# A change to a kernel

A Trainium2 kernel in raw Bass. Each change is traced through the code before it is run; then its result is given, and at the end why.

## The inputs

From the reference program:

~~~python
kernel_name = 'mk_xattn_ffn_d2_seqx_r8_960f4d'
~~~

The reference program's inputs, by name, type and shape:

~~~text
x: float32 [16, 128, 128]
ctx_1024: float32 [16, 77, 128]
L0_xattn_Wq: float32 [128, 128]
L0_xattn_bq: float32 [128]
L0_xattn_Wk: float32 [128, 128]
L0_xattn_bk: float32 [128]
L0_xattn_Wv: float32 [128, 128]
L0_xattn_bv: float32 [128]
L0_xattn_Wo: float32 [128, 128]
L0_xattn_bo: float32 [128]
L0_ffn_wqkv: float32 [2, 128, 1536]
L0_ffn_q_scale: float32 [2, 64]
L0_ffn_k_scale: float32 [2, 64]
L0_ffn_wo: float32 [2, 512, 128]
L0_ffn_ln_g: float32 [2, 128]
L0_ffn_ln_b: float32 [2, 128]
L0_ffn_w1: float32 [2, 128, 682]
L0_ffn_b1: float32 [2, 682]
L0_ffn_w2: float32 [2, 341, 128]
L0_ffn_b2: float32 [2, 128]
L1_xattn_Wq_c: float32 [128, 128]
L1_xattn_bq_c: float32 [128]
L1_xattn_Wk_s: float32 [128, 128]
L1_xattn_bk_s: float32 [128]
L1_xattn_Wv_s: float32 [128, 128]
L1_xattn_bv_s: float32 [128]
L1_xattn_Wq_s: float32 [128, 128]
L1_xattn_bq_s: float32 [128]
L1_xattn_Wk_c: float32 [128, 128]
L1_xattn_bk_c: float32 [128]
L1_xattn_Wv_c: float32 [128, 128]
L1_xattn_bv_c: float32 [128]
L1_xattn_Wg: float32 [128, 256]
L1_xattn_bg: float32 [128]
L1_ffn_w1: float32 [512, 128]
L1_ffn_conv_w: float32 [512, 1, 3]
L1_ffn_conv_b: float32 [512]
L1_ffn_w2: float32 [128, 512]
~~~

## The kernel

This version passes the check below. Parts that the changes do not touch are left out, as marked.

~~~python
from contextlib import ExitStack
import numpy as np
import concourse.bass as bass
from concourse import mybir
F32 = mybir.dt.float32
BF16 = mybir.dt.bfloat16
ALU = mybir.AluOpType
ACT = mybir.ActivationFunctionType
AX = mybir.AxisListType
B, T, D, S = 16, 128, 128, 77
NB = 4
NG = B // NB
LAYERS, HEADS, DH = 2, 8, 64
HALF = HEADS // 2
INNER = HEADS * DH
HID = 341
HT = (128, 128, HID - 256)
DHID = 512
TOPK = int(2 * np.log(T))
MAGIC = 1.5 * 2.0 ** 23
NEG = -1.0e30
LN_EPS = 1e-5
CORR_SCALE = 1.0 / np.sqrt(D)
NBANKS = 8
CONST_COLS = {}
def constant_array():
# ... lines 27 to 32 left out
    dft = np.concatenate([cosines, sines], axis=1)
# ... lines 34 to 58 left out
    at = 0
# ... lines 60 to 64 left out
CONST_WIDTH = max(b for _, b in CONST_COLS.values())
WEIGHTS = {"corr_w": 4 * 128, "corr_bv": 1, "lngb": 2 * LAYERS, "b1": LAYERS * 6, "cb": 7,
# ... lines 67 to 73 left out
def weight_array(i):
# ... lines 75 to 83 left out
    for l in range(LAYERS):
        for j, rows in enumerate(HT):
            for part in range(2):
                at = part * HID + 128 * j
# ... lines 88 to 94 left out
    cross = ("q_c", "k_s", "v_s", "q_s", "k_c", "v_c", "g")
# ... lines 96 to 109 left out
    def __init__(self, sem, per_group, step=1):
        self.sem, self.per_group, self.step = sem, per_group * step, step
# ... lines 112 to 116 left out
class Chain(Signal):
    def __init__(self, sem, per_group):
        super().__init__(sem, per_group)
        self.n = 0
    def link(self, eng, g, ins):
        self.n += 1
        self.raised_by(ins)
        self.wait(eng, g, self.n)
ATTN_BANKS, FF_BANKS, FINISH_BANKS = 4, 2, 2
PAIRS = NB // 2
# ... lines 127 to 142 left out
        part, _, step = word.rpartition(":")
        name, *numbers = step.split(".")
        yield (part or "attn", name, *(int(n) for n in numbers))
def psum_units(part):
# ... lines 147 to 163 left out
    if part == "ff":
        last = [u for u in units if u[1:3] == (LAYERS - 1, PAIRS - 1)]
# ... lines 166 to 170 left out
class Banks:
    def __init__(self, order, tensors, filled, freed):
        self.tensors, self.filled, self.freed = tensors, filled, freed
        self.at = {name: n for n, name in enumerate(order)}
# ... lines 175 to 185 left out
    def fills(self, name, ins):
        ins.then_inc(self.filled[self.at[name] % self.nbanks], 1)
# ... lines 188 to 193 left out
    def frees(self, name, ins):
        ins.then_inc(self.freed[self.at[name] % self.nbanks], 1)
def xattn_ffn_stack_kernel(nc, x, ctx_in, ctxT_in, consts, weights, rows_in, out):
    stack = ExitStack()
    with stack:
        def sb(name, shape, dt=F32):
            return stack.enter_context(nc.sbuf_tensor(name, shape, dt))
        def sem(name):
            return stack.enter_context(nc.semaphore(name))
        cst = sb("cst", [128, CONST_WIDTH])
        def const(name, rows=128):
            a, b = CONST_COLS[name]
            return cst[0:rows, a:b]
        ident = const("ident")
        ident_b = sb("ident_b", [128, 128], BF16)
        mask_b = sb("mask_b", [128, HALF, 128], BF16)
        ones = sb("ones", [128, 128])
        first = WEIGHT_AT["q2"][1]
        late = sb("late_weights", [128, sum(WEIGHTS.values()) - first])
# ... lines 213 to 216 left out
        corr_w = weight("corr_w").rearrange("p (n o) -> p n o", n=4)
        corr_bv = weight("corr_bv")
        lngb = weight("lngb").rearrange("p (a l) -> p a l", a=2)
        b1 = weight("b1").rearrange("p (l a j) -> p l a j", l=LAYERS, a=2)
        cb = weight("cb")
        cw = weight("cw").rearrange("p (n o) -> p n o", n=8)
        wqkv = weight("wqkv").rearrange("p (l f) -> p l f", l=LAYERS)
        wo = weight("wo").rearrange("p (l a d) -> p l a d", l=LAYERS, a=4)
        w2 = weight("w2").rearrange("p (l a d) -> p l a d", l=LAYERS, a=3)
        corr_rows = sb("corr_rows", [1, 2, 128])
        bv_cols = sb("bv_cols", [128, S])
        wvo = sb("wvo", [128, 128])
        bvo = sb("bvo", [S, 128])
        bias_f = sb("bias_f", [128, 2, 128])
        scales = sb("scales", [128, 2, LAYERS, DH])
        rope = sb("rope", [128, LAYERS, 2, 2, DH])
        w1g = sb("w1g", [128, LAYERS, 2 * HID])
        cbs = sb("cbs", [128, 3])
        qsum = sb("qsum", [128, 2])
        qscale = sb("qscale", [128, 6])
        conv_parts = sb("conv_parts", [1, 3, DHID], BF16)
        conv_b3 = sb("conv_b3", [3, DHID], BF16)
# ... lines 239 to 244 stand in the diff
        top8 = sb("top8", [B, 3, 8])
        corr_e = sb("corr_e", [B, 2, 128])
        corr_s = sb("corr_s", [B, 4])
        delay_w = sb("delay_w", [B, 2, 128])
        x0 = sb("x0", [128, NB, 128])
        hank = sb("hank", [S + 1, NB, 128])
        ctxT = sb("ctxT", [128, NB, S])
        ctxF = sb("ctxF", [128, NB, S])
        vprime = sb("vprime", [S + 1, NB, 128])
# ... lines 254 to 257 left out
        xn = sb("xn", [128, NB, 128])
        y0 = sb("y0", [128, NB, 128])
        y1 = sb("y1", [128, NB, 128])
        stats = sb("stats", [128, NB, 6])
        meanvar = sb("meanvar", [128, NB, 2])
# ... lines 263 to 270 left out
        zn = sb("zn", [128, NB, 128])
        znT = sb("znT", [128, NB, 128])
        pause = sb("pause", [128, 1])
        vareps = sb("vareps", [128, NB])
        rstd = sb("rstd", [128, NB])
        minus_half = sb("minus_half", [128, 2 * HEADS])
        yT = sb("yT", [128, NB, 128])
        sq = sb("sq", [128, 2, 2, INNER])
# ... lines 279 to 282 left out
        t_sin = sb("t_sin", [128, 2, 2, INNER])
        qk = sb("qk", [128, 2, 2, INNER])
# ... lines 285 to 288 left out
        prob = sb("prob", [128, 2, 2, HALF, 128])
        probT = sb("probT", [128, 2, HALF, 128])
        rsum = sb("rsum", [128, 2, HEADS])
        o = sb("o", [128, 2, HEADS, DH])
        oT = sb("oT", [128, 2, 4, 128])
        gel = sb("gel", [128, 3, NB * 128])
        hid = sb("hid", [128, 3, NB * 128])
# ... lines 296 to 299 left out
        silb = sb("silb", [128, 2, DHID], BF16)
        silT = sb("silT", [128, NB, 4, 128], BF16)
        amax2 = sb("amax2", [128, 4, NB])
        def within(tensor, at, shape, dt=F32):
            letters = "abcd"[:len(tensor.shape) - 1]
            flat = tensor[:, :] if len(tensor.shape) == 2 else \
                tensor[tuple([slice(None)] * len(tensor.shape))].rearrange(
                    f"p {' '.join(letters)} -> p ({' '.join(letters)})")
            size = int(np.prod(shape[1:]))
            flat = flat[0:shape[0], at:at + size]
            if len(shape) == 2:
                return flat
# ... lines 312 to 328 stand in the diff
        qcT, kcT, vc, aT = (within(cross, 512 * n, [128, NB, 128]) for n in range(4))
        c2sT, s2cT, gt = (within(gated, 512 * n, [128, NB, 128]) for n in range(3))
# ... lines 331 to 336 stand in the diff
        psum = [stack.enter_context(nc.psum_tensor(f"bank{k}", [128, 512], F32)) for k in range(NBANKS)]
        filled = [sem(f"bank{k}_filled") for k in range(NBANKS)]
        freed = [sem(f"bank{k}_freed") for k in range(NBANKS)]
        at = (0, ATTN_BANKS, ATTN_BANKS + FF_BANKS, NBANKS)
        banks, hbanks, fbanks = (Banks(psum_units(part), psum[a:b], filled[a:b], freed[a:b])
                                 for part, a, b in zip(("attn", "ff", "fin"), at, at[1:]))
        delays = nc.dram_tensor("delay_weights", [B, 2 * 128], F32, kind="Internal").ap()
        w_loaded = sem("weights_loaded")
# ... lines 345 to 353 stand in the diff
        f_norm = sem("search_tokens_normalised")
# ... lines 355 to 362 stand in the diff
        s_exp = sem("delay_exponentials_ready")
        s_delay = sem("delay_weights_ready")
        s_stored = sem("delay_weights_stored")
        x_loaded = Signal(sem("x_loaded"), 1, 16)
        ctx_loaded = Signal(sem("ctx_loaded"), 1, 16)
# ... lines 368 to 371 left out
        hvar_ready = Signal(sem("feed_forward_variance_ready"), LAYERS * PAIRS)
        hrstd_ready = Signal(sem("feed_forward_rstd_ready"), LAYERS * PAIRS)
        gel_ready = Signal(sem("gate_ready"), 3 * LAYERS * PAIRS)
# ... lines 375 to 378 left out
        sq_ready = Signal(sem("squares_ready"), 2 * NB * LAYERS)
        ssq_ready = Signal(sem("square_sums_ready"), NB * LAYERS)
        qk_ready = Signal(sem("qk_ready"), 2 * NB * LAYERS)
        nmax_ready = Signal(sem("score_max_ready"), 2 * NB * LAYERS)
# ... lines 383 to 388 left out
        silq_ready = Signal(sem("quantised_hidden_ready"), NB)
        x3_stored = Signal(sem("result_stored"), 1, 16)
        steps = Chain(sem("vector_steps"), VECTOR_STEPS)
        hsteps = Chain(sem("feed_forward_vector_steps"), 2 * LAYERS * PAIRS)
        fsteps = Chain(sem("second_part_vector_steps"), FINISH_STEPS)
# ... lines 394 to 425 stand in the diff
            def load_tokens(g):
                at_x, at_w = g[0], g[1]
                x_loaded.raised_by(sp.dma_start(
                    x0[:, :, :], bass.AP(x.tensor, at_x, [[D, T], [T * D, NB], [1, D]])))
                hank_loaded.raised_by(sp.dma_start(
                    hank[0:S, :, :], bass.AP(delays.tensor, at_w, [[1, S], [2 * T, NB], [1, T]])))
            def load_context(g, dst, loaded):
                loaded.raised_by(sp.dma_start(
                    dst[:, :, :], bass.AP(ctxT_in.tensor, g[2], [[B * S, D], [S, NB], [1, S]])))
            def addresses(g, hold=lambda v: v):
                return hold(g * (NB * T * D)), hold(g * (NB * 2 * T) + T - S), hold(g * (NB * S))
            def turn(ga, gb, more):
                hold = sp.snap if more and gb is not None else (lambda v: v)
                if gb is not None:
                    out_at = addresses(gb, hold)
                if ga is not None:
# ... lines 442 to 444 left out
                if ga is not None:
                    if more:
                        banks.wait_read(sp, ga, "vprime")
                        load_context(ahead, ctxT, ctx_loaded)
                        banks.wait_read(sp, ga, "agg")
                        load_tokens(ahead)
                    if gb is not None:
                        fbanks.wait_read(sp, gb, "g")
                        load_context(here, ctxF, ctxF_loaded)
                if gb is not None:
# ... lines 455 to 464 stand in the diff
            turn(None, NG - 1, False)
            sp.wait_ge(x3_stored.sem, 16 * (NG + 1))
        @block.gpsimd
# ... lines 468 to 475 stand in the diff
            pool.memset(ones3[:, :], 1.0)
            pool.memset(hank[:, :, :], 1.0)
            pool.memset(vx[:, :, :, :], 1.0)
            pool.memset(hid[:, 2, :], 1.0)
# ... lines 480 to 488 stand in the diff
            def rotated(g, i, part):
                (l, b), p = divmod(i, NB), i % 2
                if part == 0:
                    ssq_ready.wait(pool, g, i + 1)
                    pool_steps.link(pool, g, pool.tensor_tensor(rnorm[:, p, :], ssqc[:, p, :], minus_half[:, :],
                                                                ALU.pow))
                banks.wait_read(pool, g, (("q", "k")[part], l, b))
                pool_steps.link(pool, g, pool.tensor_tensor(t_cos[:, p, part, :], t_cos[:, p, part, :],
                                                            t_sin[:, p, part, :], ALU.add))
                if i >= 2:
                    banks.wait_read(pool, g, (("qT", "kT")[part], i - 2))
                qk_ready.raised_by(pool.tensor_tensor(
                    qk[:, p, part, :].rearrange("p (h d) -> p h d", h=HEADS),
                    t_cos[:, p, part, :].rearrange("p (h d) -> p h d", d=DH),
                    rnorm[:, p, part * HEADS:(part + 1) * HEADS].unsqueeze(2).to_broadcast([128, HEADS, DH]),
                    ALU.mult))
            def with_first_residual(g, l, pair):
                if l == 0:
                    hbanks.wait_read(pool, g, ("down", 0, pair))
                    a, b = 2 * pair, 2 * pair + 2
                    xs_ready.raised_by(pool.tensor_tensor(xs[:, a:b, :], x1[:, a:b, :], y0[:, a:b, :], ALU.add))
# ... lines 510 to 522 left out
            def group_turn(ga, gb):
                pool_steps.n = 0
                for part, name, *args in schedule():
                    before = part == "fin" or part == "ff" and tuple(args[0:2]) == (LAYERS - 1, PAIRS - 1)
                    g = gb if before else ga
                    if g is not None and name in work:
                        work[name](g, *args)
                assert ga is None or pool_steps.n == POOL_STEPS, pool_steps.n
            group_turn(0, None)
            with pool.Fori(0, NG - 1) as g:
                group_turn(g + 1, g)
            group_turn(None, NG - 1)
        @block.vector
        def _(dve):
            def link0(ins):
# ... lines 538 to 549 stand in the diff
                    dve.tensor_tensor(rope[:, l, part, 0, :], table[:, part, 0, :], scales[:, part, l, :],
                                      ALU.mult)
                    dve.tensor_tensor(
                        rope[:, l, part, 1, :].rearrange("p (c d) -> p c d", c=2),
# ... lines 554 to 622 stand in the diff
            link0(dve.match_replace(left[:, 0, :], top8[:, 0, :], corr[:, :], -3.0e38))
            link0(dve.max(top8[:, 1, :], left[:, 0, :]))
            link0(dve.memset(top8[:, 2, :], -3.0e38))
            link0(dve.tensor_copy(top8[:, 2, 0:TOPK - 8], top8[:, 1, 0:TOPK - 8]))
            link0(dve.match_replace(left[:, 1, :], top8[:, 2, :], left[:, 0, :], -3.0e38))
            dve.tensor_scalar(corr_s[:, 0:1], top8[:, 0, 0:1], -1.0, None, ALU.mult).then_inc(s_shift, 1)
            dve.wait_ge(s_exp, 1)
            link0(dve.scalar_tensor_tensor(corr_e[:, 1, :], left[:, 1, :], -2.9e38, corr_e[:, 0, :],
                                           ALU.is_le, ALU.mult))
            link0(dve.tensor_reduce(corr_s[:, 1:2], corr_e[:, 1, :], AX.X, ALU.add))
# ... lines 633 to 638 stand in the diff
                chain.link(dve, g, last)
                dve.memset(pause[:, :], 0.0)
                for b in batches:
                    last = dve.bn_aggr(mv[:, b, :], st[:, b, :])
                chain.link(dve, g, last)
                ready.raised_by(dve.tensor_scalar(ve[:, batches[0]:batches[-1] + 1],
                                                  mv[:, batches[0]:batches[-1] + 1, 1], LN_EPS, None, ALU.add))
            def normalise(g, n, src, dst, mv, rs, rs_ready, batches=range(NB)):
                rs_ready.wait(dve, g, n)
                for b in batches:
                    last = dve.tensor_scalar(dst[:, b, :], src(b), mv[:, b, 0:1], rs[:, b:b + 1],
                                             ALU.subtract, ALU.mult)
                return last
            def context_values(g):
                banks.wait_filled(dve, g, "vprime")
                u = banks["vprime"]
                ins = dve.tensor_tensor(vprime[0:S, :, :], u[0:S, :].rearrange("p (b e) -> p b e", b=NB),
                                        bvo[:, :].unsqueeze(1).to_broadcast([S, NB, 128]), ALU.add)
                banks.frees("vprime", ins)
# ... lines 658 to 710 left out
            def shifted_norm(g, l, pair):
# ... lines 712 to 714 left out
                def src(b):
# ... lines 716 to 727 left out
            def stack_output(g, l, pair):
                name, a, b = ("down", l, pair), 2 * pair, 2 * pair + 2
                hbanks.wait_filled(dve, g, name)
                dst, src = (y0, y1) if l < LAYERS - 1 else (x2, xs)
# ... lines 732 to 734 left out
            def z_moments(g):
                hbanks.wait_read(dve, g, ("down", LAYERS - 1, PAIRS - 1))
# ... lines 737 to 772 left out
            def quantised_tokens(g):
                fsteps.link(dve, g, normalise(g, 2, lambda b: x3[:, b, :], zn, fmeanvar, frstd, frstd_ready))
                fsteps.link(dve, g, dve.tensor_reduce(amax[:, 0, :], zn[:, :, :], AX.X, ALU.max,
                                                     apply_absolute_value=True))
                token_scales(g, amax)
                fsteps.link(dve, g, dve.tensor_scalar(amax[:, 3, :], amax[:, 0, :], 1.0 / 127.0, None, ALU.mult))
                for b in range(NB):
                    last = dve.tensor_scalar(yq[:, b, :], zn[:, b, :], amax[:, 1, b:b + 1], MAGIC,
                                             ALU.mult, ALU.add)
                fsteps.link(dve, g, last)
                for b in range(NB):
                    last = dve.tensor_scalar(yd[:, b, :], yq[:, b, :], MAGIC, amax[:, 3, b:b + 1],
                                             ALU.subtract, ALU.mult)
                yd_ready.raised_by(last)
            def quantised_hidden(g, b):
# ... lines 788 to 790 left out
                fsteps.link(dve, g, dve.tensor_reduce(am[:, 0, :], sil[:, p, :], AX.X, ALU.max,
                                                     apply_absolute_value=True))
                token_scales(g, am)
                fsteps.link(dve, g, dve.tensor_scalar(am[:, 3, :], am[:, 0, :], qscale[:, 4:5], None, ALU.mult))
                fsteps.link(dve, g, dve.tensor_scalar(silq[:, p, :], sil[:, p, :], am[:, 1, :], MAGIC,
                                                     ALU.mult, ALU.add))
                silq_ready.raised_by(dve.tensor_scalar(silb[:, p, :], silq[:, p, :], MAGIC, 127.0,
                                                       ALU.subtract, ALU.min))
            def result(g):
                fbanks.wait_filled(dve, g, "ffn")
                for b in range(NB):
                    last = dve.scalar_tensor_tensor(x3[:, b, :], fbanks["ffn"][:, b * 128:b * 128 + 128],
                                                    amax2[:, 3, b:b + 1], x3[:, b, :], ALU.mult, ALU.add)
                fbanks.frees("ffn", last)
            work = {
                "vprime": context_values, "agg": correlated, "rot": rotary, "sm": largest, "o": outputs,
                "wo": attended, "hs": shifted_norm, "gu": gated_hidden, "down": stack_output,
                "z_moments": z_moments, "zn": cross_tokens,
                "s1": lambda g: largest_scores(g, 0), "s2": lambda g: largest_scores(g, 1),
# ... lines 810 to 820 stand in the diff
                assert gb is None or fsteps.n == FINISH_STEPS, fsteps.n
            group_turn(0, None)
            with dve.Fori(0, NG - 1) as g:
                group_turn(g + 1, g)
# ... lines 825 to 838 stand in the diff
                bk.wait_filled(act, g, name)
                ins = act.activation(dst, bk[name][0:rows, 0:cols], ACT.Copy)
                bk.frees(name, ins)
            def tokens_in(g, l, pair):
# ... lines 843 to 845 left out
                act.activation(yT[0:64, a:b, :].rearrange("p b t -> p (b t)"), u[0:64, 0:256], ACT.Copy)
                ins = act.activation(yT[64:128, a:b, 1:T],
                                     u[64:128, 0:256].rearrange("p (b t) -> p b t", b=2)[:, :, 0:T - 1], ACT.Copy)
                banks.frees(name, ins)
            def squares(g, i):
# ... lines 851 to 853 left out
                for part, name in enumerate(("q", "k")):
                    banks.wait_filled(act, g, (name, l, b))
                    sq_ready.raised_by(act.activation(sq[:, p, part, :], banks[(name, l, b)][:, :], ACT.Square))
                banks.wait_filled(act, g, ("v", l, b))
                ins = act.activation(vx[:, b, :, 0:DH],
                                     banks[("v", l, b)][:, :].rearrange("p (h d) -> p h d", h=HEADS), ACT.Copy)
# ... lines 860 to 919 left out
            work = {
# ... lines 921 to 924 left out
                "ks": lambda g: shifted_copy(g, "ks", ksT, cb[:, 1:2], cols=NB * S),
                "vs": lambda g: copy(g, fbanks, "vs", flat(vs), rows=S),
                "qs": lambda g: shifted_copy(g, "qs", qsT, cbs[:, 1:2], cols=NB * S, scale=CORR_SCALE),
# ... lines 928 to 930 left out
                "p1T": lambda g: copy(g, fbanks, "p1T", flat(p1T), rows=S),
# ... lines 932 to 935 left out
            def group_turn(ga, gb):
                for part, name, *args in schedule():
                    before = part == "fin" or part == "ff" and tuple(args[0:2]) == (LAYERS - 1, PAIRS - 1)
                    g = gb if before else ga
                    if g is not None and name in work:
                        work[name](g, *args)
            group_turn(0, None)
            with act.Fori(0, NG - 1) as g:
                group_turn(g + 1, g)
# ... lines 945 to 990 stand in the diff
                for n, part in enumerate(parts):
                    ins = pe.transpose(u[0:rows, n * width:(n + 1) * width], part,
                                       (ident if idn is None else idn)[0:width, 0:width])
                bk.fills(name, ins)
            def whole(g, bk, name, pairs, rows=128, cols=512, read=()):
                bk.wait_for(pe, g, name, read)
                for n, (lhsT, rhs) in enumerate(pairs):
# ... lines 998 to 1000 left out
            def each(g, bk, name, products, rows=128, width=128, read=()):
                bk.wait_for(pe, g, name, read)
                for m, pairs in enumerate(products):
                    for n, (lhsT, rhs) in enumerate(pairs):
# ... lines 1005 to 1007 left out
            def context_values(g):
                ctx_loaded.wait(pe, g, 1)
                each(g, banks, "vprime", [[(ctxT[:, b, :], wvo[:, :])] for b in range(NB)], rows=S)
# ... lines 1011 to 1057 left out
            def shift_tokens(g, l, pair):
# ... lines 1059 to 1061 left out
                at = CONST_COLS["ident"][0]
# ... lines 1063 to 1069 left out
            def gate_and_up(g, l, pair, j):
# ... lines 1071 to 1073 left out
                for n, part in enumerate((1, 0)):
                    at = part * HID + j * 128
# ... lines 1076 to 1126 left out
            def hidden(g, b):
                whole(g, fbanks, ("h", b), [(ydT[:, b, k:k + T], wc[:, k, :]) for k in range(3)]
                      + [(ones3[:, :], conv_b3[:, :])], read=["dT"])
            def hidden_turned(g, b):
                silq_ready.wait(pe, g, b + 1)
                turn(g, fbanks, ("hqT", b), [silb[:, b % 2, a * 128:a * 128 + 128] for a in range(4)],
                     idn=ident_b, dt=BF16)
            def output(g):
                each(g, fbanks, "ffn", [[(silT[:, b, a, :], q2T[:, a, :]) for a in range(4)] for b in range(NB)],
                     read=[("hqT", b) for b in range(NB)])
            work = {
                "vprime": context_values, "agg": correlated, "yT": tokens_in, "qkv": qkv, "turns": turns,
                "scores": scores, "pT": weights_turned, "o": weighted, "oT": out_turned, "wo": project,
                "hs": shift_tokens, "hT": hidden_in, "gu": gate_and_up, "down": down,
                "zT": tokens_turned, "qc": lambda g: token_features(g, "qc", 0),
                "ks": lambda g: context_features(g, "ks", 1), "vs": context_rows,
                "qs": lambda g: context_features(g, "qs", 3), "kc": lambda g: token_features(g, "kc", 4),
# ... lines 1144 to 1156 stand in the diff
_INS = ['x', 'ctx', 'ctxT', 'constants', 'weights', 'rows']
_OUTS = [((B, T, D), 'float32')]
def kernel(**inputs):
    import numpy as _np
    import concourse.bacc as _bacc
# ... lines 1162 to 1166 left out
    laid = {'x': given['x'], 'ctx': given['ctx_1024'], 'ctxT': given['ctx_1024'][:, ::-1].transpose(2, 0, 1),
            'constants': constant_array(), 'weights': weight_array(given), 'rows': row_array(given)}
    for name in _INS:
        a = _np.ascontiguousarray(laid[name])
        arrays[f"in_{name}_dram"] = a
        args.append(nc.dram_tensor(f"in_{name}_dram", a.shape, _mybir.dt.from_np(a.dtype), kind="ExternalInput").ap())
    for i, (shape, dtype) in enumerate(_OUTS):
        dt = _mybir.dt.from_np(_np.dtype(dtype))
        args.append(nc.dram_tensor(f"out_{i}_dram", shape, dt, kind="ExternalOutput").ap())
# ... lines 1176 to 1178 left out
~~~

## The check

Each version is built for the chip and then run in the instruction-level simulator with its race detector on. The run must end, and the outputs must be finite and agree with the reference within bounds. A version can fail by a data race, a semaphore race, a deadlock, NaN or inf, wrong values, a read of memory that it has not written, or a refusal by the build. The simulator fills memory that was never written with NaN and refuses most reads of bytes that still belong to an earlier tile.

## Change 1, to the kernel above

~~~diff
--- before.py
+++ after.py
@@ -239,6 +239,10 @@
         ones3 = sb("ones3", [3, 128], BF16)
         wc = sb("wc", [128, 3, DHID])
         q2T = sb("q2T", [128, 4, 128], BF16)
+        search_stats = sb("search_stats", [128, B, 6])
+        search_moments = sb("search_moments", [128, B, 2])
+        search_vareps = sb("search_vareps", [128, B])
+        search_rstd = sb("search_rstd", [128, B])
         spec = sb("spec", [128, B])
         corr = sb("corr", [B, 128])
         left = sb("left", [B, 2, 128])
@@ -312,17 +316,9 @@
             letters = "abcd"[:len(shape) - 1]
             return flat.rearrange(f"p ({' '.join(letters)}) -> p {' '.join(letters)}",
                                   **{c: n for c, n in zip(letters, shape[1:])})
-        conv_w = within(sq, 0, [128, 3, DHID])
-        ctx = within(sq, 3 * DHID, [S, NB, 128])
         w1 = within(t_cos, 0, [128, LAYERS, 2 * HID])
-        conv_b = within(gel, 1024, [1, DHID])
-        conv_tmp = within(hid, 0, [1, 2, DHID])
-        q1 = within(t_sin, 0, [128, DHID])
-        q2 = within(t_sin, DHID, [128, DHID])
-        spec_t = within(gel, 0, [128, 2, NB, 128])
-        spec_q = within(prob, 0, [128, NB, 128])
-        spec_k = within(prob, 512, [128, NB, 128])
-        spec_junk = within(prob, 1024, [128, NB, 128])
+        x_all = within(qk, 0, [128, B, 128])
+        ctx_all = within(prob, 0, [S, B, 128])
         cross = sb("cross", [128, 4 * 512])
         gated = sb("gated", [128, 5 * 512])
         attn = sb("attn", [128, 3 * NB * S + 3 * 512])
@@ -331,6 +327,14 @@
         mix = within(gated, 3 * 512, [128, 2, NB, 128])
         ksT, qsT, p1 = (within(attn, NB * S * n, [128, NB, S]) for n in range(3))
         vs, p1T, p2 = (within(attn, 3 * NB * S + 512 * n, [S, NB, 128]) for n in range(3))
+        xn_all = within(cross, 0, [128, B, 128])
+        spec_t = [within(buffer, 1024 * n, [128, 2, NB, 128]) for buffer in (gated, attn) for n in range(2)]
+        spec_q, spec_k = (within(probT, 512 * n, [128, NB, 128]) for n in range(2))
+        spec_product = within(oT, 0, [128, NB, 128])
+        conv_w = within(gated, 0, [128, 3, DHID])
+        q1, q2 = (within(gated, (3 + n) * DHID, [128, DHID]) for n in range(2))
+        conv_b = within(cross, 0, [1, DHID])
+        conv_tmp = within(cross, DHID, [1, 2, DHID])
         yq, yd = (within(gated, 512 * n, [128, NB, 128]) for n in range(2))
         sil = within(cross, 0, [128, 2, DHID])
         silq = within(cross, 1024, [128, 2, DHID])
@@ -345,9 +349,16 @@
         c_loaded = sem("constants_loaded")
         conv_loaded = sem("conv_bias_parts_loaded")
         pool_set = sem("pool_constants_set")
-        prep_pe = sem("prep_products_ready")
+        w1_loaded = sem("ff_weights_loaded")
+        q_loaded = sem("quantised_weights_loaded")
+        late_loaded = sem("late_weights_loaded")
+        prep_pe = sem("set_up_products_ready")
+        prep_sums = sem("magnitude_sums_ready")
+        bv_ready = sem("bv_columns_ready")
+        qsum_ready = sem("magnitude_row_sums_ready")
+        conv_split = sem("conv_bias_split")
+        prep_taken = sem("set_up_products_taken")
         prep_dve = Chain(sem("prep_vector_steps"), 0)
-        prep_act = sem("prep_scalar_steps")
         f_loaded = sem("search_inputs_loaded")
         f_var = sem("search_variance_ready")
         f_rstd = sem("search_rstd_ready")
@@ -355,8 +366,6 @@
         f_spec = sem("search_tokens_transformed")
         f_copied = sem("search_transform_copied")
         f_proj = sem("search_projected")
-        f_taken = sem("search_projection_taken")
-        f_chain = Chain(sem("search_vector_steps"), 4)
         s_spec = sem("spectra_ready")
         s_corr = sem("correlation_ready")
         s_shift = sem("correlation_shift_ready")
@@ -394,32 +403,27 @@
         pool_steps = Chain(sem("pool_steps"), POOL_STEPS)
         block = stack.enter_context(nc.Block())
         weight_loads = [0]
-        prep_steps = []
         @block.sync
         def _(sp):
-            def load(dst, src):
-                sp.dma_start(dst, src).then_inc(w_loaded, 16)
-                weight_loads[0] += 1
-            sp.dma_start(cst[:, :], consts).then_inc(c_loaded, 16)
+            def load(dst, src, loaded=w_loaded):
+                sp.dma_start(dst, src).then_inc(loaded, 16)
+                if loaded is w_loaded:
+                    weight_loads[0] += 1
             def packed(name, last=None):
                 return weights[:, WEIGHT_AT[name][0]:WEIGHT_AT[last or name][1]]
             def row(name):
                 return rows_in[:, ROW_AT[name][0]:ROW_AT[name][1]]
+            load(x_all, x.rearrange("b t d -> t b d"), f_loaded)
+            load(cst[:, :], consts, c_loaded)
             load(early[:, :], packed("corr_w", "cb"))
             load(corr_rows[:, :, :].rearrange("p a n -> p (a n)"), rows_in[:, 0:256])
-            load(scales[:, :, :, :].rearrange("p a l d -> p (a l d)"), row("scales")[0].partition_broadcast(128))
-            load(w1.rearrange("p l f -> p (l f)"), packed("w1"))
-            load(q1, packed("q1"))
-            load(q2, packed("q2"))
-            load(conv_w.rearrange("p k c -> p (k c)"), row("conv_w")[0].partition_broadcast(128))
-            load(conv_b[:, :], row("conv_b"))
+            load(ctx_all, ctx_in.rearrange("b t d -> t b d"), f_loaded)
+            load(w1.rearrange("p l f -> p (l f)"), packed("w1"), w1_loaded)
+            load(scales[:, :, :, :].rearrange("p a l d -> p (a l d)"), row("scales")[0].partition_broadcast(128),
+                 w1_loaded)
             for b in range(NB):
-                load(vprime[S:S + 1, b, :], row("bo"))
-            load(late[:, :], packed("cw", "w2"))
-            with sp.Fori(0, NG) as g:
-                sp.wait_ge(f_spec, g + 1)
-                sp.dma_start(x0[:, :, :], x.rearrange("(g b) t d -> g t b d", b=NB)[g]).then_inc(f_loaded, 16)
-                sp.dma_start(ctx[:, :, :], ctx_in.rearrange("(g b) t d -> g t b d", b=NB)[g]).then_inc(f_loaded, 16)
+                load(vprime[S:S + 1, b, :], row("bo"), late_loaded)
+            load(late[:, :], packed("cw", "w2"), late_loaded)
             sp.wait_ge(s_delay, 1)
             sp.dma_start(delays, delay_w[:, :, :].rearrange("b a t -> b (a t)")).then_inc(s_stored, 16)
             sp.wait_ge(s_stored, 16)
@@ -455,10 +459,18 @@
                     fbanks.wait_read(sp, gb, "ffn")
                     x3_stored.raised_by(sp.dma_start(
                         bass.AP(out.tensor, out_at[0], [[D, T], [T * D, NB], [1, D]]), x3[:, :, :]))
+            sp.wait_ge(pool_set, 1)
             load_tokens(addresses(0))
             load_context(addresses(0), ctxT, ctx_loaded)
             load_context(addresses(0), ctxF, ctxF_loaded)
+            load(q1, packed("q1"), q_loaded)
+            load(q2, packed("q2"), q_loaded)
+            load(conv_w.rearrange("p k c -> p (k c)"), row("conv_w")[0].partition_broadcast(128), q_loaded)
+            load(conv_b[:, :], row("conv_b"), q_loaded)
             turn(0, None, True)
+            sp.wait_ge(conv_split, 1)
+            for n in range(3):
+                sp.dma_start(conv_b3[n:n + 1, :], conv_parts[:, n, :]).then_inc(conv_loaded, 16)
             with sp.Fori(0, NG - 2) as g:
                 turn(g + 1, g, True)
             turn(NG - 1, NG - 2, False)
@@ -468,8 +480,6 @@
         def _(pool):
             for k in range(NBANKS):
                 pool.sem_inc(freed[k], 1)
-            pool.sem_inc(f_spec, 1)
-            pool.sem_inc(s_spec, 1)
             pool.sem_inc(x3_stored.sem, 16)
             pool.memset(minus_half[:, :], -0.5)
             pool.memset(ones[:, :], 1.0)
@@ -480,9 +490,8 @@
             pool.memset(yT[:, :, :], 0.0)
             pool.memset(ydT[:, :, :], 0.0).then_inc(pool_set, 1)
             pool.wait_ge(pool_set, 1)
-            with pool.Fori(0, NG) as g:
-                pool.wait_ge(f_var, g + 1)
-                pool.tensor_tensor(rstd[:, :], vareps[:, :], minus_half[:, 0:NB], ALU.pow).then_inc(f_rstd, 1)
+            pool.wait_ge(f_var, 1)
+            pool.tensor_tensor(search_rstd[:, :], search_vareps[:, :], minus_half[:, :], ALU.pow).then_inc(f_rstd, 1)
             def deviation(g, n, ready, ve, rs, raised, a, b):
                 ready.wait(pool, g, n)
                 raised.raised_by(pool.tensor_tensor(rs[:, a:b], ve[:, a:b], minus_half[:, a:b], ALU.pow))
@@ -538,12 +547,35 @@
                 prep_dve.n += 1
                 ins.then_inc(prep_dve.sem, 1)
                 dve.wait_ge(prep_dve.sem, prep_dve.n)
-            dve.wait_ge(c_loaded, 16)
+            dve.wait_ge(f_loaded, 16)
+            for b in range(B):
+                last = dve.bn_stats(search_stats[:, b, :], x_all[:, b, :])
+            link0(last)
+            for b in range(B):
+                last = dve.bn_aggr(search_moments[:, b, :], search_stats[:, b, :])
+            link0(last)
+            dve.tensor_scalar(search_vareps[:, :], search_moments[:, :, 1], LN_EPS, None, ALU.add).then_inc(f_var, 1)
             dve.wait_ge(w_loaded, 16 * weight_loads[0])
-            dve.wait_ge(pool_set, 1)
-            dve.tensor_copy(ident_b[:, :], ident)
-            dve.tensor_copy(mask_b[:, :, :], const("mask").unsqueeze(1).to_broadcast([128, HALF, 128]))
-            dve.tensor_copy(bv_cols[:, :], corr_bv[:, 0:1].to_broadcast([128, S]))
+            dve.tensor_copy(bv_cols[:, :], corr_bv[:, 0:1].to_broadcast([128, S])).then_inc(bv_ready, 1)
+            dve.wait_ge(f_rstd, 1)
+            for g in range(NG):
+                for b in range(NB * g, NB * g + NB):
+                    last = dve.tensor_scalar(xn_all[:, b, :], x_all[:, b, :], search_moments[:, b, 0:1],
+                                             search_rstd[:, b:b + 1], ALU.subtract, ALU.mult)
+                last.then_inc(f_norm, 1)
+            dve.wait_ge(prep_pe, 1)
+            link0(dve.tensor_copy(bias_f[:, :, :].rearrange("p a o -> p (a o)"), psum[6][:, 0:256]))
+            dve.tensor_copy(wvo[:, :], psum[6][:, 256:384])
+            dve.tensor_copy(bvo[:, :], psum[6][0:S, 384:512])
+            for l in range(LAYERS):
+                for part in range(2):
+                    at = 6 * l + 3 * part
+                    dve.tensor_tensor(b1[:, l, part, 0:2], b1[:, l, part, 0:2],
+                                      psum[7][:, at:at + 2], ALU.add)
+                    last = dve.tensor_tensor(b1[0:HT[2], l, part, 2:3], b1[0:HT[2], l, part, 2:3],
+                                             psum[7][0:HT[2], at + 2:at + 3], ALU.add)
+            last.then_inc(prep_taken, 1)
+            dve.wait_ge(w1_loaded, 32)
             table = const("rope").rearrange("p (a c d) -> p a c d", a=2, c=2)
             for l in range(LAYERS):
                 for part in range(2):
@@ -554,69 +586,21 @@
                         table[:, part, 1, :].rearrange("p (c d) -> p c d", c=2),
                         scales[:, part, l, :].rearrange("p (c d) -> p c d", c=2)[:, ::-1, :], ALU.mult)
                 dve.tensor_scalar(w1g[:, l, :], w1[:, l, :], lngb[:, 0, l:l + 1], None, ALU.mult)
+            for g in range(NG):
+                dve.wait_ge(f_proj, g + 1)
+                dve.tensor_tensor(spec_q[:, :, :], psum[2 * g][:, :].rearrange("p (b c) -> p b c", b=NB),
+                                  bias_f[:, 0, :].unsqueeze(1).to_broadcast([128, NB, 128]), ALU.add)
+                link0(dve.tensor_tensor(
+                    spec_k[:, :, :], psum[2 * g + 1][:, :].rearrange("p (b c) -> p b c", b=NB),
+                    bias_f[:, 1, :].unsqueeze(1).to_broadcast([128, NB, 128]), ALU.add))
+                link0(dve.tensor_tensor(spec_product[:, :, :], spec_q[:, :, :], spec_k[:, :, :], ALU.mult))
+                dve.tensor_reduce(spec[:, g * NB:(g + 1) * NB], spec_product[:, :, :], AX.X,
+                                  ALU.add).then_inc(s_spec, 1)
+            dve.tensor_copy(ident_b[:, :], ident)
+            dve.tensor_copy(mask_b[:, :, :], const("mask").unsqueeze(1).to_broadcast([128, HALF, 128]))
             dve.tensor_scalar(cbs[:, 0:1], cb[:, 0:1], CORR_SCALE, None, ALU.mult)
             dve.tensor_scalar(cbs[:, 1:2], cb[:, 3:4], CORR_SCALE, None, ALU.mult)
             dve.tensor_scalar(cbs[:, 2:3], cb[:, 6:7], 0.5, None, ALU.mult)
-            link0(dve.tensor_copy(conv_parts[:, 0, :], conv_b[:, :]))
-            link0(dve.tensor_tensor(conv_tmp[:, 0, :], conv_b[:, :], conv_parts[:, 0, :], ALU.subtract))
-            link0(dve.tensor_copy(conv_parts[:, 1, :], conv_tmp[:, 0, :]))
-            link0(dve.tensor_tensor(conv_tmp[:, 1, :], conv_tmp[:, 0, :], conv_parts[:, 1, :], ALU.subtract))
-            link0(dve.tensor_copy(conv_parts[:, 2, :], conv_tmp[:, 1, :]))
-            for n, w in enumerate((q1, q2)):
-                last = dve.tensor_reduce(qsum[:, n:n + 1], w, AX.X,
-                                         ALU.add, apply_absolute_value=True)
-            link0(last)
-            dve.wait_ge(prep_pe, 1)
-            link0(dve.tensor_scalar(qscale[:, 0:2], psum[0][:, 0:2], 1.0 / (DHID * D), 1e-5, ALU.mult, ALU.max))
-            link0(dve.reciprocal(qscale[:, 2:4], qscale[:, 0:2]))
-            for n, w in enumerate((q1, q2)):
-                link0(dve.tensor_scalar(w, w, qscale[:, 2 + n:3 + n], MAGIC, ALU.mult, ALU.add))
-                link0(dve.tensor_scalar(w, w, MAGIC, 1.0, ALU.subtract, ALU.min))
-            link0(dve.tensor_scalar(q1, q1, -1.0, None, ALU.max))
-            dve.tensor_scalar(q2T[:, :, :].rearrange("p a o -> p (a o)"), q2, -1.0, None, ALU.max)
-            dve.tensor_scalar(qscale[:, 4:5], qscale[:, 1:2], 1.0 / 127.0, None, ALU.mult)
-            link0(dve.tensor_scalar(conv_w, conv_w, qscale[:, 0:1], None, ALU.mult))
-            for k in range(3):
-                dve.tensor_tensor(wc[:, k, :], q1, conv_w[:, k, :], ALU.mult)
-            dve.wait_ge(prep_pe, 2)
-            dve.tensor_copy(bias_f[:, :, :].rearrange("p a o -> p (a o)"), psum[6][:, 0:256])
-            for l in range(LAYERS):
-                for part in range(2):
-                    at = 6 * l + 3 * part
-                    dve.tensor_tensor(b1[:, l, part, 0:2], b1[:, l, part, 0:2],
-                                      psum[7][:, at:at + 2], ALU.add)
-                    last = dve.tensor_tensor(b1[0:HT[2], l, part, 2:3], b1[0:HT[2], l, part, 2:3],
-                                             psum[7][0:HT[2], at + 2:at + 3], ALU.add)
-            link0(last)
-            dve.tensor_copy(wvo[:, :], psum[3][:, 0:128])
-            link0(dve.tensor_copy(bvo[:, :], psum[3][0:S, 128:256]))
-            prep_steps.append(prep_dve.n)
-            with dve.Fori(0, NG) as g:
-                f_chain.n = 0
-                dve.wait_ge(f_loaded, g * 32 + 32)
-                for b in range(NB):
-                    last = dve.bn_stats(stats[:, b, :], x0[:, b, :])
-                f_chain.link(dve, g, last)
-                dve.memset(pause[:, :], 0.0)
-                for b in range(NB):
-                    last = dve.bn_aggr(meanvar[:, b, :], stats[:, b, :])
-                f_chain.link(dve, g, last)
-                dve.tensor_scalar(vareps[:, :], meanvar[:, :, 1], LN_EPS, None, ALU.add).then_inc(f_var, 1)
-                dve.wait_ge(f_rstd, g + 1)
-                for b in range(NB):
-                    last = dve.tensor_scalar(xn[:, b, :], x0[:, b, :], meanvar[:, b, 0:1], rstd[:, b:b + 1],
-                                             ALU.subtract, ALU.mult)
-                last.then_inc(f_norm, 1)
-                dve.wait_ge(f_proj, g + 1)
-                dve.tensor_tensor(spec_q[:, :, :], psum[2][:, :].rearrange("p (b c) -> p b c", b=NB),
-                                  bias_f[:, 0, :].unsqueeze(1).to_broadcast([128, NB, 128]), ALU.add)
-                f_chain.link(dve, g, dve.tensor_tensor(
-                    spec_k[:, :, :], psum[3][:, :].rearrange("p (b c) -> p b c", b=NB),
-                    bias_f[:, 1, :].unsqueeze(1).to_broadcast([128, NB, 128]), ALU.add))
-                f_chain.link(dve, g, dve.tensor_tensor(spec_junk[:, :, :], spec_q[:, :, :], spec_k[:, :, :],
-                                                       ALU.mult))
-                dve.tensor_reduce(spec[:, bass.ds(g * NB, NB)], spec_junk[:, :, :], AX.X,
-                                  ALU.add).then_inc(s_spec, 1)
             dve.wait_ge(s_corr, 1)
             link0(dve.tensor_copy(corr[:, :], psum[0][0:B, 0:128]))
             link0(dve.max(top8[:, 0, :], corr[:, :]))
@@ -633,6 +617,32 @@
             link0(dve.reciprocal(corr_s[:, 2:3], corr_s[:, 1:2]))
             dve.tensor_scalar(delay_w[:, :, :], corr_e[:, 1, ::-1].unsqueeze(1).to_broadcast([B, 2, 128]),
                               corr_s[:, 2:3], None, ALU.mult).then_inc(s_delay, 1)
+            def magnitudes():
+                dve.wait_ge(q_loaded, 64)
+                for n, w in enumerate((q1, q2)):
+                    last = dve.tensor_reduce(qsum[:, n:n + 1], w, AX.X, ALU.add, apply_absolute_value=True)
+                last.then_inc(qsum_ready, 1)
+                link0(dve.tensor_copy(conv_parts[:, 0, :], conv_b[:, :]))
+                link0(dve.tensor_tensor(conv_tmp[:, 0, :], conv_b[:, :], conv_parts[:, 0, :], ALU.subtract))
+                link0(dve.tensor_copy(conv_parts[:, 1, :], conv_tmp[:, 0, :]))
+                link0(dve.tensor_tensor(conv_tmp[:, 1, :], conv_tmp[:, 0, :], conv_parts[:, 1, :], ALU.subtract))
+                dve.tensor_copy(conv_parts[:, 2, :], conv_tmp[:, 1, :]).then_inc(conv_split, 1)
+            def rounded_weights():
+                dve.wait_ge(prep_sums, 1)
+                link0(dve.tensor_scalar(qscale[:, 0:2], psum[NBANKS - 1][:, 0:2], 1.0 / (DHID * D), 1e-5, ALU.mult,
+                                        ALU.max))
+                link0(dve.reciprocal(qscale[:, 2:4], qscale[:, 0:2]))
+                for n, w in enumerate((q1, q2)):
+                    link0(dve.tensor_scalar(w, w, qscale[:, 2 + n:3 + n], MAGIC, ALU.mult, ALU.add))
+                    link0(dve.tensor_scalar(w, w, MAGIC, 1.0, ALU.subtract, ALU.min))
+                link0(dve.tensor_scalar(q1, q1, -1.0, None, ALU.max))
+            def tap_weights():
+                dve.tensor_scalar(q2T[:, :, :].rearrange("p a o -> p (a o)"), q2, -1.0, None, ALU.max)
+                dve.tensor_scalar(qscale[:, 4:5], qscale[:, 1:2], 1.0 / 127.0, None, ALU.mult)
+                link0(dve.tensor_scalar(conv_w, conv_w, qscale[:, 0:1], None, ALU.mult))
+                for k in range(3):
+                    last = dve.tensor_tensor(wc[:, k, :], q1, conv_w[:, k, :], ALU.mult)
+                link0(last)
             def moments(g, src, chain, st, mv, ve, ready, batches=range(NB)):
                 for b in batches:
                     last = dve.bn_stats(st[:, b, :], src(b))
@@ -810,11 +820,14 @@
                 "p1": lambda g: probabilities(g, 0), "p2": lambda g: probabilities(g, 1),
                 "mix": gated_sum, "mixT": mixed, "quant": quantised_tokens, "hq": quantised_hidden,
                 "ffn": result}
+            first_turn = {"zn": magnitudes, "mix": rounded_weights, "quant": tap_weights}
             def group_turn(ga, gb):
                 steps.n = fsteps.n = 0
                 for part, name, *args in schedule():
                     before = part == "fin" or part == "ff" and tuple(args[0:2]) == (LAYERS - 1, PAIRS - 1)
                     g = gb if before else ga
+                    if gb is None and part == "fin" and name in first_turn:
+                        first_turn[name]()
                     if g is not None and name in work:
                         work[name](g, *args)
                 assert ga is None or steps.n == VECTOR_STEPS, steps.n
@@ -825,14 +838,12 @@
             group_turn(None, NG - 1)
         @block.scalar
         def _(act):
-            act.wait_ge(prep_dve.sem, 5)
-            for n in range(3):
-                act.dma_start(conv_b3[n:n + 1, :], conv_parts[:, n, :]).then_inc(conv_loaded, 16)
-            with act.Fori(0, NG) as g:
-                act.wait_ge(f_spec, g + 2)
-                act.activation(spec_t[:, 0, :, :].rearrange("p b f -> p (b f)"), psum[0][:, :], ACT.Copy)
-                act.activation(spec_t[:, 1, :, :].rearrange("p b f -> p (b f)"), psum[1][:, :],
-                               ACT.Copy).then_inc(f_copied, 1)
+            for g in range(NG):
+                act.wait_ge(f_spec, g + 1)
+                for n in range(2):
+                    ins = act.activation(spec_t[g][:, n, :, :].rearrange("p b f -> p (b f)"),
+                                         psum[2 * g + n][:, :], ACT.Copy)
+                ins.then_inc(f_copied, 1)
             act.wait_ge(s_shift, 1)
             act.activation(corr_e[:, 0, :], corr[:, :], ACT.Exp, bias=corr_s[:, 0:1]).then_inc(s_exp, 1)
             def copy(g, bk, name, dst, rows=128, cols=512):
@@ -945,46 +956,53 @@
             group_turn(None, NG - 1)
         @block.tensor
         def _(pe):
-            pe.wait_ge(pool_set, 1)
             pe.wait_ge(c_loaded, 16)
             pe.wait_ge(w_loaded, 16 * weight_loads[0])
-            pe.wait_ge(prep_dve.sem, 6)
-            pe.matmul(psum[0][:, 0:2], ones[:, :], qsum[:, :], start=True, stop=True).then_inc(prep_pe, 1)
             sums = const("sums", 1)
             for n in range(2):
                 pe.matmul(psum[6][:, n * 128:n * 128 + 128], sums[:, n * 128:n * 128 + 128],
                           corr_rows[:, n, :], start=True, stop=True)
+            pe.matmul(psum[6][:, 256:384], corr_w[:, 2, :], corr_w[:, 3, :], start=True, stop=True)
+            pe.wait_ge(bv_ready, 1)
+            pe.matmul(psum[6][0:S, 384:512], bv_cols[:, :], corr_w[:, 3, :], start=True, stop=True)
+            pe.wait_ge(w1_loaded, 32)
             for l in range(LAYERS):
                 for part in range(2):
                     for j in range(3):
                         at, c = part * HID + j * 128, 6 * l + 3 * part + j
                         ins = pe.matmul(psum[7][0:HT[j], c:c + 1], w1[:, l, at:at + HT[j]], lngb[:, 1, l:l + 1],
                                         start=True, stop=True)
-            pe.matmul(psum[3][:, 0:128], corr_w[:, 2, :], corr_w[:, 3, :], start=True, stop=True)
-            pe.matmul(psum[3][0:S, 128:256], bv_cols[:, :], corr_w[:, 3, :], start=True,
-                      stop=True).then_inc(prep_pe, 1)
-            pe.wait_ge(prep_dve.sem, prep_steps[0])
+            ins.then_inc(prep_pe, 1)
             dft = const("dft")
-            with pe.Fori(0, NG) as g:
+            def transform(g):
                 pe.wait_ge(f_norm, g + 1)
+                if g == 0:
+                    pe.wait_ge(f_loaded, 32)
+                if g == NG - 1:
+                    pe.wait_ge(prep_taken, 1)
                 for b in range(NB):
-                    pe.matmul(psum[0][:, b * 128:b * 128 + 128], xn[:, b, :], dft, start=True, stop=True)
-                    ins = pe.matmul(psum[1][:, b * 128:b * 128 + 128], ctx[:, b, :], dft[0:S, :], start=True,
-                                    stop=True)
+                    at, u = slice(b * 128, b * 128 + 128), NB * g + b
+                    pe.matmul(psum[2 * g][:, at], xn_all[:, u, :], dft, start=True, stop=True)
+                    ins = pe.matmul(psum[2 * g + 1][:, at], ctx_all[:, u, :], dft[0:S, :], start=True, stop=True)
                 ins.then_inc(f_spec, 1)
+            def projected(g):
                 pe.wait_ge(f_copied, g + 1)
-                pe.wait_ge(s_spec, g + 1)
                 for b in range(NB):
-                    pe.matmul(psum[2][:, b * 128:b * 128 + 128], spec_t[:, 0, b, :], corr_w[:, 0, :], start=True,
-                              stop=True)
-                    ins = pe.matmul(psum[3][:, b * 128:b * 128 + 128], spec_t[:, 1, b, :], corr_w[:, 1, :],
-                                    start=True, stop=True)
+                    for n in range(2):
+                        ins = pe.matmul(psum[2 * g + n][:, b * 128:b * 128 + 128], spec_t[g][:, n, b, :],
+                                        corr_w[:, n, :], start=True, stop=True)
                 ins.then_inc(f_proj, 1)
-            pe.wait_ge(s_spec, NG + 1)
+            transform(0)
+            for g in range(1, NG):
+                transform(g)
+                projected(g - 1)
+            projected(NG - 1)
+            pe.wait_ge(s_spec, NG)
             pe.matmul(psum[0][0:B, 0:128], spec[:, :], const("inverse_dft"), start=True,
                       stop=True).then_inc(s_corr, 1)
+            pe.wait_ge(pool_set, 1)
             pe.wait_ge(s_delay, 1)
-            pe.wait_ge(conv_loaded, 48)
+            pe.wait_ge(late_loaded, 16 * (NB + 1))
             def turn(g, bk, name, parts, rows=128, width=128, idn=None, dt=None, read=()):
                 bk.wait_for(pe, g, name, read)
                 u = bk[name] if dt is None else bk[name][:, :].bitcast(dt)
@@ -1144,13 +1162,21 @@
                 "vc": token_rows, "s1": scores_s1, "s2": scores_s2, "p1T": probabilities_turned,
                 "c2s": context_weighted, "a": interpolated, "s2c": tokens_weighted, "g": gate,
                 "mixT": mixed_turned, "dT": quantised_turned, "h": hidden, "hqT": hidden_turned, "ffn": output}
+            def magnitude_sums():
+                pe.wait_ge(qsum_ready, 1)
+                pe.matmul(psum[NBANKS - 1][:, 0:2], ones[:, :], qsum[:, :], start=True,
+                          stop=True).then_inc(prep_sums, 1)
+            first_turn = {"p1T": magnitude_sums}
             def group_turn(ga, gb):
                 for part, name, *args in schedule():
                     before = part == "fin" or part == "ff" and tuple(args[0:2]) == (LAYERS - 1, PAIRS - 1)
                     g = gb if before else ga
+                    if gb is None and part == "fin" and name in first_turn:
+                        first_turn[name]()
                     if g is not None and name in work:
                         work[name](g, *args)
             group_turn(0, None)
+            pe.wait_ge(conv_loaded, 48)
             with pe.Fori(0, NG - 1) as g:
                 group_turn(g + 1, g)
             group_turn(None, NG - 1)
~~~

### Trace

1. The hunks in order.
   - New SBUF tensors: `search_stats`, `search_moments`, `search_vareps`, `search_rstd`.
   - Views: `x_all` on `qk`, `ctx_all` on `prob`, `xn_all` and `conv_b`/`conv_tmp` on `cross`, `spec_t[0..3]` on `gated` and `attn`, `spec_q`/`spec_k` on `probT`, `spec_product` on `oT`, `conv_w`/`q1`/`q2` on `gated`.
   - Semaphores: `w1_loaded`, `q_loaded`, `late_loaded`, `prep_sums`, `bv_ready`, `qsum_ready`, `conv_split`, `prep_taken` are added; `prep_act`, `f_taken`, `f_chain` are removed.
   - Sync: loads are split over semaphores. `x_all` and `ctx_all` both raise `f_loaded`; quantised weights and the `conv_b3` copy come later.
   - Pool: two early increments are removed and one power replaces a loop.
   - Vector: the search is unrolled, with banks `2*g` and `2*g+1`; quantised preparation moves into three hooks of the first turn.
   - Scalar: four unrolled copy pairs.
   - Tensor: set-up products go to banks 6 and 7, `transform`/`projected` are pipelined, and `magnitude_sums` uses bank 7.

2. Do the views fit? `qk` has 2*2*512 = 2048 words and `x_all` needs 16*128 = 2048. `prob` has 2*2*4*128 = 2048 and `ctx_all` needs 2048 on 77 partitions. `cross` has 2048. `gated` has 2560, filled by 1536+512+512. `attn` has 924+1536 = 2460, and two views of 1024 fit. `probT` and `oT` hold 1024 each. New tensors take 384+128+64+64 bytes per partition. This closes.

3. Load counts. `w_loaded` has two loads, early and `corr_rows`, so `16 * weight_loads[0]` is 32. `w1_loaded` has two loads and is waited at 32. `late_loaded` has four `vprime` rows plus `late`, 80, waited at `16 * (NB + 1)` = 80. `q_loaded` has four loads, 64, waited at 64. `conv_loaded` reaches 48, waited at 48. Each of these waits asks for the full total.

4. `f_loaded`. Sync issues `load(x_all, x.rearrange("b t d -> t b d"), f_loaded)` first. After `cst`, `early` and `corr_rows` it issues `load(ctx_all, ctx_in.rearrange("b t d -> t b d"), f_loaded)`. No wait stands between them on that queue, so both can be in flight. The total is 32. The vector engine begins with `dve.wait_ge(f_loaded, 16)` and then runs `dve.bn_stats(search_stats[:, b, :], x_all[:, b, :])`. Can only the token load meet that 16?

5. The Trainium skill's DMA page says that completion is not FIFO per issuing engine. It also says that a semaphore shared by two DMAs in flight can reach a threshold by the later DMA's early engine increments before the earlier one has landed. For `x_all` with 128 partitions, 16 engines each post +1. For `ctx_all` with 77 partitions and an HWDGE copy, k is the largest number up to 16 that divides the slowest dimension, 77, so 11; the sequencer writes 16-11 = 5 at once. For example, 11 increments from `x_all` plus 5 from `ctx_all` give 16 while five engines of `x_all` are unfinished. The full 16 of `ctx_all` would do as well. Nothing earlier makes the vector engine wait for `x_all`: this is its first wait. The removed loop waited for `g * 32 + 32`, the sum of both loads. The new threshold can be met by different sets of increments, and the read that follows is not ordered after the writes of `x_all`. This is a fault.

6. The tensor engine's use: at `g == 0` it waits `f_loaded` 32, the full total, before reading `ctx_all`. Correct.

7. Constants on the vector engine: its `c_loaded` wait is gone. Before reading `const("rope")` or `ident` it waits `prep_pe` 1, which the tensor engine raises after its own `c_loaded` wait. Its `pool_set` wait is also gone; later vector work follows filled banks from the tensor engine, which waits `pool_set` before the turns. Sync waits `pool_set` before loading `hank`. Closed.

8. Search pipeline. At g=0 `transform(0)` fills banks 0 and 1, `f_spec` becomes 1, and the scalar engine waits 1 and raises `f_copied` to 1. The tensor engine runs `transform(1)` into banks 2 and 3, then `projected(0)` waits `f_copied` 1 and rewrites banks 0 and 1. The vector engine waits `f_proj` 1 and reads them. At g=3 `transform(3)` first waits `prep_taken`, raised after the vector reads of banks 6 and 7, then writes them. `s_corr` comes after `s_spec` reaches 4, so bank 0 is free. No bank meets two engines here.

9. Buffer reuse. `q1`, `q2`, `conv_w` and `conv_b` are loaded after `s_stored`, which follows `s_delay`, `s_corr` and so all projections out of `spec_t` and transforms of `xn_all`. The deferred loads overwrite nothing that is still read.

10. The hooks. In turn 0 `gb` is None, so `fin` work is off and `cross`/`gated` hold the preparation. `magnitudes` waits `q_loaded` and raises `qsum_ready`; `magnitude_sums` waits it and raises `prep_sums`; `rounded_weights` waits that. With `zn`, `p1T`, `mix` in this schedule order there is no cycle; the schedule text is left out. `conv_split` releases the `conv_b3` copies, and the tensor engine's wait for 48 comes after its turn 0, while sync has only to finish `turn(0, None, True)`. No cycle is visible.

11. Weighing. The fault at `f_loaded` is structural: two unordered DMAs raise one semaphore and a waiter asks for half the sum. A detector that asks which increments can meet a wait finds it at the vector engine's first wait, ahead of any data read. The unordered read of `x_all` is the second face of the same fault. The forecast is a semaphore race; a detector that takes same-queue DMAs as ordered would leave a pass possible.

Verdict before the run: it fails with a semaphore race (chance of passing: 13 in 100).

### Result

The version failed with a semaphore race.

~~~text
SemaphoreRace: DVE (I-560) waits for semaphore $130 search_inputs_loaded >= 16, which can be met by SP (I-52) (incremented it to 16) and also by SP (I-56) (incremented it to 32): on hardware the wait may pass after either.
~~~

## Trying a fix

Step 5 found this fault. The message's SP (I-52) is the `x_all` load and SP (I-56) the `ctx_all` load; $130 is `f_loaded`, and the DVE wait is `dve.wait_ge(f_loaded, 16)`. The repair gives the context load its own count; waiting for 32 would hold the moments behind the context.

~~~diff
--- before.py
+++ after.py
@@ -361,4 +361,5 @@
         prep_dve = Chain(sem("prep_vector_steps"), 0)
         f_loaded = sem("search_inputs_loaded")
+        f_ctx_loaded = sem("search_context_loaded")
         f_var = sem("search_variance_ready")
         f_rstd = sem("search_rstd_ready")
@@ -418,5 +419,5 @@
             load(early[:, :], packed("corr_w", "cb"))
             load(corr_rows[:, :, :].rearrange("p a n -> p (a n)"), rows_in[:, 0:256])
-            load(ctx_all, ctx_in.rearrange("b t d -> t b d"), f_loaded)
+            load(ctx_all, ctx_in.rearrange("b t d -> t b d"), f_ctx_loaded)
             load(w1.rearrange("p l f -> p (l f)"), packed("w1"), w1_loaded)
             load(scales[:, :, :, :].rearrange("p a l d -> p (a l d)"), row("scales")[0].partition_broadcast(128),
@@ -978,5 +979,5 @@
                 pe.wait_ge(f_norm, g + 1)
                 if g == 0:
-                    pe.wait_ge(f_loaded, 32)
+                    pe.wait_ge(f_ctx_loaded, 16)
                 if g == NG - 1:
                     pe.wait_ge(prep_taken, 1)
~~~

Each of the two semaphores now has one load and a wait for its full 16. The tensor engine still reads `xn_all` only after `f_norm`, which follows the token load, and `ctx_all` only after its own count. One more semaphore should fit in the 256 on the core, of which some are reserved. The remaining risk is a hidden fault: `magnitude_sums` uses bank 7 outside the bank counters, and its reader `rounded_weights` frees nothing, so a later fill rests on the left-out schedule. Chance of passing: 77 in 100.

The patched version passed the check.

The run confirms the forecast: the race is gone and nothing it hid shows in the simulator (the patched version was not run on a chip). The patch cures the fault. It adds no wait, keeps the token moments free of the context load, and gives up one more semaphore. The doubt about bank 7 in the forecast rested on the left-out schedule; the pass raised no fault there. No other printed place needs the same mending.

## Why change 1 failed

The rule that decides the case: when two DMAs that can be in flight together raise one semaphore, no count of that semaphore short of the full sum of both by itself shows that either has landed. It comes from the Trainium skill's DMA page. The kernel before the change kept it by waiting for `g * 32 + 32` and by letting sync issue the next pair only after `f_spec`.

On a chip, by that page, early increments of the context load can fill the count while engines of the token load are unfinished. `bn_stats` and the later `xn_all` would then use tokens that had not landed. The page reports stale reads on trn2 in this pattern, so a chip would be exposed too; it was not run.

The trace in hindsight. The forecast was right. Steps 4 and 5 decided it, and both hold: two loads with no wait between, one semaphore, a wait for half the sum. Step 6 also holds: 32 was the full total for the tensor engine.

Step 10 rested in part on the left-out schedule text. The patched version leaves the hooks, the bank pipeline and the deferred loads of steps 7 to 10 as they were, so its pass settles those doubts for the simulator. The closing doubt of step 11, that same-queue DMAs might be taken as ordered, is settled by the message. The trace named no independent second fault, and the run showed none.

To carry over. When a change puts two loads that can be in flight together on one semaphore, check that every wait asks for the full sum of both. A wait for the first load alone needs that load to have its own semaphore, or the second load to be issued only after the first has landed. That both come from one queue is not enough.
